# A change to a kernel

A Trainium2 kernel in raw Bass. Each change is traced through the code before it is run; then its result is given, and at the end why.

## The inputs

From the reference program:

~~~python
kernel_name = 'mk_adj_resnorm_d1_adj_r2_7bb461'
_drawn_inputs = setup_inputs
def setup_inputs(seed: int=0):
    np.random.seed(seed)
    _w = jnp.asarray
    def _rec_inputs():
        import jax
        import jax.numpy as jnp
        _gk = jax.random.key(seed)
        x = 7.22e-05 + 1 * jax.random.normal(jax.random.fold_in(_gk, 1), (16, 512, 512), jnp.float32)
        _w = (1.0 + jnp.arange(512, dtype=jnp.float32)) ** (-0.5)
        _w = _w / _w.mean()
        _pij = jnp.clip(0.0078125 * _w[:, None] * _w[None, :], 0.0, 1.0)
        _a = jax.random.uniform(jax.random.fold_in(_gk, 2), (512, 512)) < _pij
        _a = jnp.logical_or(_a, jnp.eye(512, dtype=bool))
        _af = _a.astype(jnp.float32)
        adj = _af
        return (x, adj)
    x, adj = _rec_inputs()
    def _L0_gnn_setup():
        import jax, jax.numpy as jnp
        import numpy as np
        EPS = 1e-08
        def _row_stochastic_causal(A, causal_mask):
            A = A * causal_mask
            deg = jnp.maximum(A.sum(axis=-1, keepdims=True), EPS)
            return A / deg
        key = jax.random.key(seed)
        k = jax.random.split(key, 5)
        B, N, D = (4, 1024, 512)
        s = 1.0 / np.sqrt(D)
        h = jax.random.normal(k[0], (B, N, D), dtype=jnp.float32)
        W_lang = jax.random.normal(k[1], (D, D), dtype=jnp.float32) * s
        W_grav = jax.random.normal(k[2], (D, D), dtype=jnp.float32) * s
        W_V = jax.random.normal(k[3], (D, D), dtype=jnp.float32) * s
        W_O = jax.random.normal(k[4], (D, D), dtype=jnp.float32) * s
        causal_mask = jnp.tril(jnp.ones((N, N), dtype=jnp.float32))
        gate_logit = jnp.zeros((), jnp.float32)
        log_sigma = jnp.zeros((), jnp.float32)
        return {'h': h, 'causal_mask': causal_mask, 'W_lang': W_lang, 'W_grav': W_grav, 'W_V': W_V, 'W_O': W_O, 'gate_logit': gate_logit, 'log_sigma': log_sigma}
    _L0_gnn_all = _L0_gnn_setup()
    _L0_gnn_in = {k: v for k, v in _L0_gnn_all.items() if k in ('W_lang', 'W_grav', 'W_V', 'W_O', 'gate_logit', 'log_sigma')}
    del _L0_gnn_all
    return {'x': x, 'adj': adj, 'L0_gnn_W_lang': _L0_gnn_in['W_lang'], 'L0_gnn_W_grav': _L0_gnn_in['W_grav'], 'L0_gnn_W_V': _L0_gnn_in['W_V'], 'L0_gnn_W_O': _L0_gnn_in['W_O'], 'L0_gnn_gate_logit': _L0_gnn_in['gate_logit'], 'L0_gnn_log_sigma': _L0_gnn_in['log_sigma']}
def setup_inputs(seed=0):
    import zlib
    import numpy as np
    out = dict(_drawn_inputs(seed))
    spreads = {}
    factors = {}
    for name, (base, spread) in spreads.items():
        noise = np.random.default_rng([zlib.crc32(name.encode()), seed]).standard_normal(out[name].shape)
        drawn = base * np.exp(spread * noise) if base else spread * noise
        out[name] = jnp.asarray(drawn.astype(out[name].dtype))
    for name, factor in factors.items():
        out[name] = (out[name] * factor).astype(out[name].dtype)
    return out
~~~

## The kernel

This version passes the check below. Parts that the changes do not touch are left out, as marked.

~~~python
from contextlib import ExitStack
import concourse.bass as bass
from concourse import mybir
ALU = mybir.AluOpType
ACT = mybir.ActivationFunctionType
F32 = mybir.dt.float32
F32R = mybir.dt.float32r
P = 128
EPS_DEG = 1e-8
EPS_NORM = 1e-8
EPS_LN = 1e-5
RING = 4
Q = 32
WARM_UP = 10
G_BLOCKS = [(0, 1, 2), (1, 2, 3), (2, 3), (0, 3)]
OFF_BLOCKS = [(i, j) for i in range(4) for j in G_BLOCKS[i] if j != i]
START = [(kind, k) for k in range(4) for kind in ("xT", "wgT")] + [("wlT", k) for k in range(4)]
PROLOGUE = ([("zg", k) for k in range(4)] + [("zl", k) for k in range(3)] + [("wvo", k) for k in range(4)]
            + [("zl", 3)] + [("u", k) for k in range(4)])
BATCH = ([("zg", 1, 0), ("hsq", 0, 0), ("zg", 1, 1), ("zg", 1, 2), ("zg", 1, 3), ("zl", 1, 0), ("r", 0, 0),
          ("zl", 1, 1), ("zl", 1, 2), ("zl", 1, 3), ("u", 1, 0), ("u", 1, 1), ("u", 1, 2),
          ("u", 1, 3), ("out", 0, 0), ("out", 0, 1), ("out", 0, 2),
          ("out", 0, 3)])
LAST = (BATCH[:10]
        + [("u", 1, 0), ("kT", 0, 0), ("kT", 0, 1), ("out", 0, 0), ("hsq", 1, 0), ("kT", 0, 2), ("kT", 0, 3),
           ("out", 0, 1), ("out", 0, 2), ("r", 1, 0), ("u", 1, 1), ("u", 1, 2), ("u", 1, 3), ("kT", 1, 0),
           ("out", 0, 3), ("kT", 1, 1), ("out", 1, 0), ("kT", 1, 2), ("out", 1, 1), ("kT", 1, 3), ("out", 1, 2),
           ("out", 1, 3)])
SPLIT = ("zg", "zl", "u", "kT")
assert len(BATCH) % 2 == 0
def splits(tiles):
    return [t for t in tiles if t[0] in SPLIT]
class Stream:
    def __init__(self, names, tiles, split, first):
        self.place = {t: n for n, t in enumerate(names)}
        self.place_split = {t: n for n, t in enumerate(splits(names))}
        self.tiles, self.split, self.first = tiles, split, first
    def number(self, name):
        return self.tiles + self.place[name]
    def upto(self, name):
        return self.tiles + (self.place[name] + 1)
    def split_upto(self, name):
        return self.split + (self.place_split[name] + 1)
    def bank(self, name):
        return (self.first + self.place[name]) % RING
def graph_attention(nc, x, adj, w_lang, w_grav, w_v, w_o, gate_logit, log_sigma, out):
    B, N, D = x.shape
    T = N // P
    QN = P // Q
# ... lines 50 to 54 left out
    x_blocks = x.rearrange("b (c j) (k a i) -> b a j k c i", j=Q, k=T, i=Q)
    w_o_blocks = w_o.rearrange("(c j) (k a i) -> a j k c i", j=Q, k=T, i=Q)
    def natural(w):
        return w.rearrange("(t p) d -> p t d", p=P)
    with ExitStack() as ctx:
        def sb(name, shape, dt=F32):
            return ctx.enter_context(nc.sbuf_tensor(name, shape, dt))
        def sem(name):
            return ctx.enter_context(nc.semaphore(name))
        def hi_lo(name):
            return sb(name + "_hi", [P, T, D], F32R), sb(name + "_lo", [P, T, D], F32R)
        wgT, wlT, wvo = hi_lo("wgT"), hi_lo("wlT"), hi_lo("wvo")
        xT, zg, zl, kT = hi_lo("xT"), hi_lo("zg"), hi_lo("zl"), hi_lo("kT")
        u = [hi_lo("u_even"), hi_lo("u_odd")]
        xb = sb("xb", [P, T, N])
        whole = sb("whole", [P, 2, N])
        y = sb("y", [P, T, D])
        ag = sb("ag", [P, T, N])
        al = sb("al", [P, T, N])
        mask = sb("mask", [P, T, N])
        mask_r = sb("mask_r", [P, T, N])
        off = sb("off", [P, len(OFF_BLOCKS), P])
# ... lines 77 to 79 left out
        hsq = sb("hsq", [P, T])
        nsq = sb("nsq", [P, T])
# ... lines 82 to 102 left out
        g_bank = [ctx.enter_context(nc.psum_tensor(f"g_bank{i}", [P, N], F32)) for i in range(T)]
        ring = [ctx.enter_context(nc.psum_tensor(f"ring{i}", [P, N], F32)) for i in range(RING)]
        xb_loaded, y_loaded, stored = sem("xb_loaded"), sem("y_loaded"), sem("stored")
# ... lines 106 to 115 left out
        whole_transposed, whole_hi, whole_split = sem("whole_transposed"), sem("whole_hi"), sem("whole_split")
        stream_ready, hi_written, evacuated = sem("stream_ready"), sem("hi_written"), sem("evacuated")
        gg_rows, gg_diag, gg_off, gg_full = sem("gg_rows"), sem("gg_diag"), sem("gg_off"), sem("gg_full")
        gl_rows, gl_diag, gl_off, gl_full = sem("gl_rows"), sem("gl_diag"), sem("gl_off"), sem("gl_full")
# ... lines 120 to 123 left out
        al_masked, k_ready = sem("al_masked"), sem("k_ready")
        deg_step = sem("deg_step")
        DEG_G, DEG_ALL = 3, 7
        kT_turned, kT_hi_written, kT_split = sem("kT_turned"), sem("kT_hi_written"), sem("kT_split")
        bn_written, moments, var_ready, rstd_ready, y_done = (
            sem("bn_written"), sem("moments"), sem("var_ready"), sem("rstd_ready"), sem("y_done"))
        block = ctx.enter_context(nc.Block())
        def all_batches(engine, batch, last_two):
            per, per_split = len(BATCH), len(splits(BATCH))
            with engine.Fori(0, (B - 2) // 2) as pair:
                for parity in range(2):
                    b = pair * 2 + parity
                    batch(b, parity, Stream(BATCH, b * per + n_pro, b * per_split + n_pro, parity * per % RING))
            b = B - 2
            last_two(b, Stream(LAST, b * per + n_pro, b * per_split + n_pro, 0))
        @block.sync
        def _(sp):
            def load_blocks(tile, blocks, loaded):
                for a in range(QN):
                    sp.dma_start(tile[a * Q:(a + 1) * Q, :, :].rearrange("j k (c i) -> j k c i", i=Q),
                                 blocks[a]).then_inc(loaded, 16)
            def store_rows(b, rows=y):
                for i in range(T):
                    sp.wait_ge(y_done, b * T + (i + 1))
                    sp.dma_start(out_rows[b][i], rows[:, i, :]).then_inc(stored, 16)
            def load_residual(b):
                sp.wait_ge(stored, b * (16 * T))
                sp.dma_start(y[:, :, :], x_rows[b]).then_inc(y_loaded, 16)
            for k in range(T):
                sp.dma_start(y[:, :, k * P:(k + 1) * P], x_rows[0][:, :, k * P:(k + 1) * P])\
                    .then_inc(x0_loaded[k], 16)
            sp.dma_start(wl_nat[:, :, :], natural(w_lang)).then_inc(wl_loaded, 16)
            sp.dma_start(wv_nat[:, :, :], natural(w_v)).then_inc(wv_loaded, 16)
            load_blocks(wo_blocks, w_o_blocks, wo_loaded)
            sp.dma_start(gate_in, gate_logit.to_broadcast([P, 1])).then_inc(scalars_loaded, 16)
            sp.dma_start(sig_in, log_sigma.to_broadcast([P, 1])).then_inc(scalars_loaded, 16)
            sp.dma_start(mask[:, :, :], natural(adj)).then_inc(adj_loaded, 16)
            sp.wait_ge(wv_split, T)
            load_blocks(xb, x_blocks[1], xb_loaded)
            def batch(b, parity, stream):
                sp.wait_ge(whole_transposed, b * T + 2 * T)
                load_blocks(xb, x_blocks[b + 2], xb_loaded)
                store_rows(b)
                load_residual(b + 1)
            def last_two(b, stream):
                sp.wait_ge(whole_transposed, b * T + 2 * T)
                sp.dma_start(y_last[:, :, :], x_rows[b + 1]).then_inc(y_last_loaded, 16)
                store_rows(b)
                store_rows(b + 1, y_last)
            all_batches(sp, batch, last_two)
            sp.wait_ge(stored, 16 * T * B)
        @block.tensor
        def _(pe):
            def claim_bank(n):
                if not isinstance(n, int) or n >= RING:
                    pe.wait_ge(evacuated, n - (RING - 1))
            def transposed(bank, blocks):
                for j, blk in enumerate(blocks):
                    last = nc.tensor.transpose(bank[:, j * P:(j + 1) * P], blk, ident[:, :])
                return last
# ... lines 184 to 188 left out
            def product(psum, left, right):
                for k in range(T):
                    last = product_step(psum, left, right, k)
                return last
            def column_block(pair, i):
                return lambda k: tuple(t[:, k, i * P:(i + 1) * P] for t in pair)
            def whole_row(pair):
                return lambda k: tuple(t[:, k, :] for t in pair)
            def project(bank, kind, i):
                if kind == "zg":
                    last = product(bank[:, :], column_block(wgT, i), whole_row(xT))
                elif kind == "zl":
                    last = product(bank[:, :], column_block(wlT, i), whole_row(xT))
                else:
                    last = product(bank[:, :], column_block(xT, i), whole_row(wvo))
                last.then_inc(stream_ready, 1)
# ... lines 205 to 211 left out
            def mirror(full):
                for s, (i, j) in enumerate(OFF_BLOCKS):
                    last = nc.tensor.transpose(g_bank[j][:, i * P:(i + 1) * P], off[:, s, :], ident[:, :])
                last.then_inc(full, 1)
# ... lines 216 to 262 left out
            class Steps:
                def __init__(self, b, stream):
                    self.b, self.stream = b, stream
                def begin(self, name):
                    claim_bank(self.stream.number(name))
                    return ring[self.stream.bank(name)]
                def gram_g(self, db, row_tiles=range(T)):
                    for i in row_tiles:
                        gram_row(zg, i, gg_rows)
                def gram_l(self, db):
                    for i in range(T):
                        pe.wait_ge(exp_arg, (self.b + db) * T + (i + 1))
                        gram_row(zl, i, gl_rows)
                def mirror_g(self, db):
                    pe.wait_ge(gg_off, (self.b + db) * T + T)
                    mirror(gg_full)
                    pe.wait_ge(hsq_widened, (self.b + db) + 1)
                    self.column_as_rows("hsq", db, hsq_wide)
                def mirror_l(self, db):
                    pe.wait_ge(gl_off, (self.b + db) * T + T)
                    mirror(gl_full)
                def r_as_rows(self, db):
                    pe.wait_ge(r_widened, (self.b + db) + 1)
                    self.column_as_rows("r", db, r_wide)
                def column_as_rows(self, kind, db, wide):
                    bank = self.begin((kind, db, 0))
                    nc.tensor.transpose(bank[:, 0:P], wide[:, :, :].rearrange("p s t -> p (s t)"), ident[:, :])\
                        .then_inc(stream_ready, 1)
                def project(self, kind, i):
                    bank = self.begin((kind, 1, i))
                    if (kind, i) == ("zg", 0):
                        pe.wait_ge(whole_split, self.b * T + 2 * T)
                    project(bank, kind, i)
                def transpose_k(self, db, i):
                    bank = self.begin(("kT", db, i))
                    pe.wait_ge(k_ready, (self.b + db) * T + (i + 1))
                    transposed(bank, [al[:, i, j * P:(j + 1) * P] for j in range(T)]).then_inc(stream_ready, 1)
                def transpose_whole_k(self):
                    for i in range(T):
                        pe.wait_ge(k_ready, self.b * T + (i + 1))
                        transposed(g_bank[i], [al[:, i, j * P:(j + 1) * P] for j in range(T)]).then_inc(kT_turned, 1)
                def aggregate(self, db, i, parity):
                    bank = self.begin(("out", db, i))
                    if ("kT", db, i) in self.stream.place:
                        pe.wait_ge(evacuated, self.stream.upto(("kT", db, i)))
                    else:
                        pe.wait_ge(kT_split, self.b * T + (i + 1))
                    kT_i = [t[:, i, :].rearrange("p (k n) -> p k n", n=P) for t in kT]
                    product(bank[:, :], lambda k: tuple(t[:, k, :] for t in kT_i), whole_row(u[parity]))\
                        .then_inc(stream_ready, 1)
            def batch(b, parity, stream):
                s = Steps(b, stream)
                s.gram_g(0)
                s.project("zg", 0)
                s.mirror_g(0)
                for i in range(1, T):
                    s.project("zg", i)
                s.gram_l(0)
                s.project("zl", 0)
                s.mirror_l(0)
                s.r_as_rows(0)
                for i in range(1, T):
                    s.project("zl", i)
                for i in range(3):
                    s.project("u", i)
                s.transpose_whole_k()
                s.project("u", 3)
                for i in range(T):
                    s.aggregate(0, i, parity)
            def last_two(b, stream):
                s = Steps(b, stream)
                s.gram_g(0)
                s.project("zg", 0)
                s.mirror_g(0)
                for i in range(1, T):
                    s.project("zg", i)
                s.gram_l(0)
                s.project("zl", 0)
                s.mirror_l(0)
                s.r_as_rows(0)
                for i in range(1, T):
                    s.project("zl", i)
                s.project("u", 0)
                pe.wait_ge(evacuated, stream.upto(("zg", 1, T - 1)))
                pe.wait_ge(al_masked, b * T + T)
                s.gram_g(1, range(T - 1))
                s.transpose_k(0, 0)
                s.gram_g(1, [T - 1])
                s.transpose_k(0, 1)
                s.aggregate(0, 0, 0)
                s.mirror_g(1)
                s.transpose_k(0, 2)
                s.transpose_k(0, 3)
                s.aggregate(0, 1, 0)
                s.gram_l(1)
                s.aggregate(0, 2, 0)
                s.r_as_rows(1)
                s.mirror_l(1)
                s.project("u", 1)
                s.project("u", 2)
                s.project("u", 3)
                s.transpose_k(1, 0)
                s.aggregate(0, 3, 0)
                s.transpose_k(1, 1)
                pe.wait_ge(evacuated, stream.upto(("u", 1, T - 1)))
                for i in range(T):
                    s.aggregate(1, i, 1)
                    if i + 2 < T:
                        s.transpose_k(1, i + 2)
            all_batches(pe, batch, last_two)
        @block.scalar
        def _(act):
# ... lines 375 to 379 left out
            def split_hi(bank, ready, pair, i):
                act.wait_ge(stream_ready, ready)
                nc.scalar.activation(pair[0][:, i, :], bank[:, :], ACT.Copy).then_inc(hi_written, 1)
            def whole_hi_part(b, k, pair):
                act.wait_ge(whole_transposed, b * T + (k + 1))
                nc.scalar.activation(pair[0][:, k, :], whole[:, k % 2, :], ACT.Copy).then_inc(whole_hi, 1)
# ... lines 386 to 404 left out
            class Steps:
                def __init__(self, b, stream):
                    self.b, self.stream = b, stream
                def hi(self, kind, db, i, pair):
                    name = (kind, db, i)
                    split_hi(ring[self.stream.bank(name)], self.stream.upto(name), pair, i)
                def hi_k(self, i):
                    act.wait_ge(kT_turned, self.b * T + (i + 1))
                    nc.scalar.activation(kT[0][:, i, :], g_bank[i][:, :], ACT.Copy).then_inc(kT_hi_written, 1)
                def copy_off(self, db, diag_read, done, row_tiles=range(T)):
                    for i in row_tiles:
                        mine = [s for s, (a, _) in enumerate(OFF_BLOCKS) if a == i]
                        j0 = OFF_BLOCKS[mine[0]][1]
                        act.wait_ge(diag_read, (self.b + db) * T + (i + 1))
                        nc.scalar.activation(off[:, mine[0]:mine[-1] + 1, :],
                                             g_bank[i][:, j0 * P:(j0 + len(mine)) * P]
                                             .rearrange("p (c n) -> p c n", n=P), ACT.Copy).then_inc(done, 1)
                def widen(self, db, ready, count, col, wide, done):
                    act.wait_ge(ready, count)
                    nc.scalar.activation(wide[:, :, :], col[:, :].unsqueeze(1).to_broadcast([P, P // T, T]),
                                         ACT.Copy).then_inc(done, 1)
                def widen_hsq(self, db):
                    self.widen(db, gg_diag, (self.b + db) * T + T, hsq, hsq_wide, hsq_widened)
                def widen_r(self, db):
                    self.widen(db, r_ready, (self.b + db) + 1, r, r_wide, r_widened)
                def exp(self, db, i):
                    act.wait_ge(exp_arg, (self.b + db) * T + (i + 1))
                    nc.scalar.activation(ag[:, i, :], ag[:, i, :], ACT.Exp, scale=inv_sigma2).then_inc(exp_done, 1)
                def scale_ag(self, db):
                    act.wait_ge(deg_step, (self.b + db) * DEG_ALL + DEG_G)
                    for i in range(T):
                        nc.scalar.activation(ag[:, i, :], ag[:, i, :], ACT.Copy, scale=scale_g[:, i:i + 1])\
                            .then_inc(ag_scaled, 1)
            def until_zl(s):
                s.copy_off(0, gg_diag, gg_off)
                s.widen_hsq(0)
                s.hi("zg", 1, 0, zg)
                s.exp(0, 0)
                s.hi("zg", 1, 1, zg)
                s.exp(0, 1)
                s.exp(0, 2)
                s.hi("zg", 1, 2, zg)
                s.exp(0, 3)
                s.hi("zg", 1, 3, zg)
                s.copy_off(0, gl_diag, gl_off)
                s.widen_r(0)
                s.hi("zl", 1, 0, zl)
                s.hi("zl", 1, 1, zl)
                s.scale_ag(0)
                s.hi("zl", 1, 2, zl)
                s.hi("zl", 1, 3, zl)
            def batch(b, parity, stream):
                s = Steps(b, stream)
                until_zl(s)
                for i in range(3):
                    s.hi("u", 1, i, u[1 - parity])
                for i in range(T):
                    s.hi_k(i)
                s.hi("u", 1, 3, u[1 - parity])
                for k in range(T):
                    whole_hi_part(b + 2, k, xT)
            def last_two(b, stream):
                s = Steps(b, stream)
                until_zl(s)
                s.hi("u", 1, 0, u[1])
                s.copy_off(1, gg_diag, gg_off, range(T - 1))
                s.hi("kT", 0, 0, kT)
                s.copy_off(1, gg_diag, gg_off, [T - 1])
                s.widen_hsq(1)
                s.hi("kT", 0, 1, kT)
                s.hi("kT", 0, 2, kT)
                s.hi("kT", 0, 3, kT)
                for i in range(T):
                    s.exp(1, i)
                s.copy_off(1, gl_diag, gl_off)
                s.widen_r(1)
                s.scale_ag(1)
                s.hi("u", 1, 1, u[1])
                s.hi("u", 1, 2, u[1])
                s.hi("u", 1, 3, u[1])
                s.hi("kT", 1, 0, kT)
                for i in range(1, T):
                    s.hi("kT", 1, i, kT)
            all_batches(act, batch, last_two)
        @block.vector
        def _(dve):
            def split_lo(bank, hi_count, pair, i):
                dve.wait_ge(hi_written, hi_count)
                nc.vector.tensor_tensor(pair[1][:, i, :], bank[:, :], pair[0][:, i, :].bitcast(F32),
                                        ALU.subtract).then_inc(evacuated, 1)
# ... lines 495 to 500 left out
            def whole_lo_part(b, k, pair):
                dve.wait_ge(whole_hi, b * T + (k + 1))
                nc.vector.tensor_tensor(pair[1][:, k, :], whole[:, k % 2, :], pair[0][:, k, :].bitcast(F32),
                                        ALU.subtract).then_inc(whole_split, 1)
            def x_transpose(b, k):
                if k == 0:
                    dve.wait_ge(xb_loaded, b * (16 * QN))
                whole_transpose(b, k, xb)
# ... lines 509 to 543 left out
            class Steps:
                def __init__(self, b, stream):
                    self.b, self.stream = b, stream
                def rows(self, db, i):
                    return (self.b + db) * T + (i + 1)
                def lo(self, kind, db, i, pair):
                    name = (kind, db, i)
                    split_lo(ring[self.stream.bank(name)], self.stream.split_upto(name), pair, i)
                def lo_k(self, i):
                    dve.wait_ge(kT_hi_written, self.rows(0, i))
                    nc.vector.tensor_tensor(kT[1][:, i, :], g_bank[i][:, :], kT[0][:, i, :].bitcast(F32),
                                            ALU.subtract).then_inc(kT_split, 1)
                def diagonals(self, db, rows_done, factor, col, done, row_tiles=range(T)):
                    for i in row_tiles:
                        dve.wait_ge(rows_done, self.rows(db, i))
                        nc.vector.scalar_tensor_tensor(
                            out=diag_out[:, i, :], in0=g_bank[i][:, i * P:(i + 1) * P], scalar=factor,
                            in1=ident[:, :], op0=ALU.mult, op1=ALU.mult, accum_out=col[:, i:i + 1])\
                            .then_inc(done, 1)
                def repeat_row(self, kind, db):
                    bank = ring[self.stream.bank((kind, db, 0))]
                    dve.wait_ge(stream_ready, self.stream.upto((kind, db, 0)))
                    nc.vector.memset(wait_carrier[:, ("hsq", "r").index(kind)], 0.0)
                    for t in range(T):
                        last = nc.vector.stream_shuffle(row[:, t * P:(t + 1) * P], bank[:, 0:P], [t] * Q)
                    last.then_inc(evacuated, 1)
                def exponent(self, db, i):
                    nc.vector.scalar_tensor_tensor(
                        out=ag[:, i, :], in0=g_bank[i][:, :], scalar=hsq[:, i:i + 1], in1=row[:, :],
                        op0=ALU.subtract, op1=ALU.subtract).then_inc(exp_arg, 1)
                def exponents_row(self, db):
                    self.repeat_row("hsq", db)
                    dve.wait_ge(gg_full, (self.b + db) + 1)
                    dve.wait_ge(evacuated, self.stream.upto(("hsq", db, 0)))
                def mask_ag(self, db, i):
                    dve.wait_ge(exp_done, self.rows(db, i))
                    nc.vector.scalar_tensor_tensor(
                        out=ag[:, i, :], in0=ag[:, i, :], scalar=1.0, in1=mask[:, i, :],
                        op0=ALU.min, op1=ALU.mult, accum_out=sum_g[:, i:i + 1]).then_inc(ag_masked, 1)
                def scale_of_ag(self, db):
                    dve.wait_ge(ag_masked, self.rows(db, T - 1))
                    step = (self.b + db) * DEG_ALL
                    nc.vector.tensor_scalar_max(deg[:, 0, :], sum_g[:, :], EPS_DEG).then_inc(deg_step, 1)
                    dve.wait_ge(deg_step, step + 1)
                    nc.vector.reciprocal(deg[:, 1, :], deg[:, 0, :]).then_inc(deg_step, 1)
                    dve.wait_ge(deg_step, step + 2)
                    nc.vector.tensor_scalar_mul(scale_g[:, :], deg[:, 1, :], w_g).then_inc(deg_step, 1)
                def clamp_norms(self, db):
                    dve.wait_ge(gl_diag, self.rows(db, T - 1))
                    nc.vector.tensor_scalar_max(nsq_max[:, :], nsq[:, :], EPS_NORM * EPS_NORM)\
                        .then_inc(r_clamped, 1)
                def scale_first_mask(self, db):
                    dve.wait_ge(evacuated, self.stream.upto(("r", db, 0)))
                    nc.vector.tensor_tensor(mask_r[:, 0, :], mask[:, 0, :], row[:, :], ALU.mult)\
                        .then_inc(first_mask_r_ready, 1)
                def mask_al(self, db, i):
                    if i == 0:
                        dve.wait_ge(gl_full, (self.b + db) + 1)
                    if db == 0:
                        dve.wait_ge(mask_r_ready, self.rows(0, i))
                    elif i == 0:
                        dve.wait_ge(first_mask_r_ready, 1)
                    else:
                        dve.wait_ge(mask_r_ready, (self.b + db) * T + i)
                    nc.vector.scalar_tensor_tensor(
                        out=al[:, i, :], in0=g_bank[i][:, :], scalar=0.0, in1=mask_r[:, i, :],
                        op0=ALU.max, op1=ALU.mult, accum_out=sum_l[:, i:i + 1]).then_inc(al_masked, 1)
                def scale_of_al(self, db, first=0, end=T, earlier=0):
                    dve.wait_ge(al_masked, self.rows(db, end - 1))
                    step = (self.b + db) * DEG_ALL + (earlier * (DEG_ALL - DEG_G))
                    c = slice(first, end)
                    nc.vector.tensor_tensor(deg[:, 2, c], sum_l[:, c], r[:, c], ALU.mult).then_inc(deg_step, 1)
                    dve.wait_ge(deg_step, step + 4)
                    nc.vector.tensor_scalar_max(deg[:, 3, c], deg[:, 2, c], EPS_DEG).then_inc(deg_step, 1)
                    dve.wait_ge(deg_step, step + 5)
                    nc.vector.reciprocal(deg[:, 4, c], deg[:, 3, c]).then_inc(deg_step, 1)
                    dve.wait_ge(deg_step, step + 6)
                    nc.vector.scalar_tensor_tensor(out=scale_l[:, c], in0=deg[:, 4, c], scalar=w_l, in1=r[:, c],
                                                   op0=ALU.mult, op1=ALU.mult).then_inc(deg_step, 1)
                    dve.wait_ge(deg_step, step + 7)
                def combine(self, db, i):
                    dve.wait_ge(ag_scaled, self.rows(db, i))
                    nc.vector.scalar_tensor_tensor(
                        out=al[:, i, :], in0=al[:, i, :], scalar=scale_l[:, i:i + 1], in1=ag[:, i, :],
                        op0=ALU.mult, op1=ALU.add).then_inc(k_ready, 1)
                def y(self, db):
                    return y_last if db else y
                def residual(self, db, i):
                    name, y_b = ("out", db, i), self.y(db)
                    if i == 0:
                        if db:
                            dve.wait_ge(y_last_loaded, 16)
                        else:
                            dve.wait_ge(y_loaded, self.b * 16)
                    dve.wait_ge(stream_ready, self.stream.upto(name))
                    nc.vector.tensor_tensor(y_b[:, i, :], ring[self.stream.bank(name)][:, :], y_b[:, i, :], ALU.add)\
                        .then_inc(evacuated, 1)
                def row_sums(self, db, i):
                    y_b = self.y(db)
                    dve.wait_ge(evacuated, self.stream.upto(("out", db, i)))
                    nc.vector.bn_stats(bn[:, i, :], y_b[:, i, :]).then_inc(bn_written, 1)
                def statistics(self, db, i):
                    dve.wait_ge(mask_ready, 1)
                    dve.wait_ge(bn_written, self.rows(db, i))
                    nc.vector.bn_aggr(mv[:, i, :], bn[:, i, :]).then_inc(moments, 1)
                    dve.wait_ge(moments, self.rows(db, i))
                    nc.vector.tensor_scalar_add(var_eps[:, i:i + 1], mv[:, i, 1:2], EPS_LN).then_inc(var_ready, 1)
                def normalise(self, db, i):
                    dve.wait_ge(rstd_ready, self.rows(db, i))
                    nc.vector.tensor_scalar(self.y(db)[:, i, :], self.y(db)[:, i, :], mv[:, i, 0:1], rstd[:, i:i + 1],
                                            ALU.subtract, ALU.mult).then_inc(y_done, 1)
            def until_zl(s):
                s.diagonals(0, gg_rows, 0.5, hsq, gg_diag)
                s.lo("zg", 1, 0, zg)
                s.exponents_row(0)
                for i in range(T):
                    s.exponent(0, i)
                s.lo("zg", 1, 1, zg)
                s.mask_ag(0, 0)
                s.mask_ag(0, 1)
                s.lo("zg", 1, 2, zg)
                s.mask_ag(0, 2)
                s.lo("zg", 1, 3, zg)
                s.mask_ag(0, 3)
                s.scale_of_ag(0)
                s.diagonals(0, gl_rows, 1.0, nsq, gl_diag)
                s.clamp_norms(0)
                s.lo("zl", 1, 0, zl)
                s.repeat_row("r", 0)
                s.lo("zl", 1, 1, zl)
                s.lo("zl", 1, 2, zl)
                s.mask_al(0, 0)
                s.mask_al(0, 1)
                s.lo("zl", 1, 3, zl)
                s.mask_al(0, 2)
                s.mask_al(0, 3)
                s.scale_of_al(0)
            def batch(b, parity, stream):
                s = Steps(b, stream)
                u_next = u[1 - parity]
                until_zl(s)
                s.lo("u", 1, 0, u_next)
                s.combine(0, 0)
                s.combine(0, 1)
                s.lo("u", 1, 1, u_next)
                s.combine(0, 2)
                s.combine(0, 3)
                s.lo("u", 1, 2, u_next)
                for i in range(T):
                    s.lo_k(i)
                s.lo("u", 1, 3, u_next)
                x_transpose(b + 2, 0)
                for i in range(T):
                    if i + 1 < T:
                        x_transpose(b + 2, i + 1)
                    whole_lo_part(b + 2, i, xT)
                    s.residual(0, i)
                    s.row_sums(0, i)
                    s.statistics(0, i)
                    if i:
                        s.normalise(0, i - 1)
                s.normalise(0, T - 1)
            def last_two(b, stream):
                s = Steps(b, stream)
                until_zl(s)
                s.lo("u", 1, 0, u[1])
                for i in range(T):
                    s.combine(0, i)
                s.diagonals(1, gg_rows, 0.5, hsq, gg_diag, range(T - 1))
# ... lines 713 to 788 left out
            def inverse_norms(b):
                pool.wait_ge(r_clamped, b + 1)
                nc.gpsimd.tensor_tensor(r[:, :], nsq_max[:, :], neg_half[:, :], ALU.pow).then_inc(r_ready, 1)
# ... lines 792 to 801 left out
            def batch(b, parity, stream):
                inverse_norms(b)
                scale_mask(stream, 0)
                inverse_deviations(b)
            def last_two(b, stream):
                inverse_norms(b)
                scale_mask(stream, 0)
                inverse_deviations(b, range(2))
                inverse_norms(b + 1)
                scale_mask(stream, 1, first=1)
                inverse_deviations(b, [2, 3])
                inverse_deviations(b + 1)
            all_batches(pool, batch, last_two)
_INS = ["x", "adj", "L0_gnn_W_lang", "L0_gnn_W_grav", "L0_gnn_W_V", "L0_gnn_W_O", "L0_gnn_gate_logit",
        "L0_gnn_log_sigma"]
def kernel(**inputs):
# ... lines 818 to 823 left out
    for name in _INS:
# ... lines 825 to 828 left out
        args.append(nc.dram_tensor(f"in_{name}_dram", a.shape, _mybir.dt.from_np(a.dtype), kind="ExternalInput").ap())
    shape = arrays["in_x_dram"].shape
    args.append(nc.dram_tensor("out_0_dram", shape, _mybir.dt.float32, kind="ExternalOutput").ap())
# ... lines 832 to 835 left out
~~~

## The check

Each version is built for the chip and then run in the instruction-level simulator with its race detector on. The run must end, and the outputs must be finite and agree with the reference within bounds. A version can fail by a data race, a semaphore race, a deadlock, NaN or inf, wrong values, a read of memory that it has not written, or a refusal by the build. The simulator fills memory that was never written with NaN and refuses most reads of bytes that still belong to an earlier tile.

## Change 1, to the kernel above

~~~diff
--- before.py
+++ after.py
@@ -18,16 +18,14 @@
 PROLOGUE = ([("zg", k) for k in range(4)] + [("zl", k) for k in range(3)] + [("wvo", k) for k in range(4)]
             + [("zl", 3)] + [("u", k) for k in range(4)])
 BATCH = ([("zg", 1, 0), ("hsq", 0, 0), ("zg", 1, 1), ("zg", 1, 2), ("zg", 1, 3), ("zl", 1, 0), ("r", 0, 0),
-          ("zl", 1, 1), ("zl", 1, 2), ("zl", 1, 3), ("u", 1, 0), ("u", 1, 1), ("u", 1, 2),
-          ("u", 1, 3), ("out", 0, 0), ("out", 0, 1), ("out", 0, 2),
-          ("out", 0, 3)])
+          ("zl", 1, 1), ("zl", 1, 2), ("zl", 1, 3), ("u", 1, 0), ("u", 1, 1), ("u", 1, 2), ("u", 1, 3)]
+         + [("out", 0, i) for i in range(4)])
 LAST = (BATCH[:10]
         + [("u", 1, 0), ("kT", 0, 0), ("kT", 0, 1), ("out", 0, 0), ("hsq", 1, 0), ("kT", 0, 2), ("kT", 0, 3),
            ("out", 0, 1), ("out", 0, 2), ("r", 1, 0), ("u", 1, 1), ("u", 1, 2), ("u", 1, 3), ("kT", 1, 0),
            ("out", 0, 3), ("kT", 1, 1), ("out", 1, 0), ("kT", 1, 2), ("out", 1, 1), ("kT", 1, 3), ("out", 1, 2),
            ("out", 1, 3)])
 SPLIT = ("zg", "zl", "u", "kT")
-assert len(BATCH) % 2 == 0
 def splits(tiles):
     return [t for t in tiles if t[0] in SPLIT]
 class Stream:
@@ -124,9 +122,20 @@
         al_masked, k_ready = sem("al_masked"), sem("k_ready")
         deg_step = sem("deg_step")
         DEG_G, DEG_ALL = 3, 7
-        kT_turned, kT_hi_written, kT_split = sem("kT_turned"), sem("kT_hi_written"), sem("kT_split")
         bn_written, moments, var_ready, rstd_ready, y_done = (
             sem("bn_written"), sem("moments"), sem("var_ready"), sem("rstd_ready"), sem("y_done"))
+        k_blocks = sem("k_blocks")
+        kT_hi_written = sem("kT_hi_written")
+        kT_split = sem("kT_split")
+        off_stored = sem("off_stored")
+        off_loaded = sem("off_loaded")
+        k_turned = nc.dram_tensor("k_turned", [T, P, N], F32).ap()
+        k_by_part = k_turned.rearrange("t (b j) (d r) -> t d j b r", j=Q, d=QN)
+        k_stored = [sem(f"k_stored{i}") for i in range(T)]
+        k_loaded = [sem(f"k_loaded{i}") for i in range(T)]
+        off_turned = nc.dram_tensor("off_turned", [2, P, len(OFF_BLOCKS) * P], F32).ap()
+        off_by_part = off_turned.rearrange("g (b j) (d r) -> g d j b r", j=Q, d=QN)
+        off_wide = off[:, :, :].rearrange("p s n -> p (s n)")
         block = ctx.enter_context(nc.Block())
         def all_batches(engine, batch, last_two):
             per, per_split = len(BATCH), len(splits(BATCH))
@@ -160,17 +169,51 @@
             sp.dma_start(mask[:, :, :], natural(adj)).then_inc(adj_loaded, 16)
             sp.wait_ge(wv_split, T)
             load_blocks(xb, x_blocks[1], xb_loaded)
-            def batch(b, parity, stream):
-                sp.wait_ge(whole_transposed, b * T + 2 * T)
-                load_blocks(xb, x_blocks[b + 2], xb_loaded)
+            def turn_off(which, b, rows_done):
+                g = ("g", "l").index(which)
+                sp.wait_ge(rows_done, b * T + T)
+                sp.dma_start(off_turned[g], off_wide).then_inc(off_stored, 16)
+                sp.wait_ge(off_stored, b * 32 + (g + 1) * 16)
+                for d in range(QN):
+                    sp.dma_start(off_wide[d * Q:(d + 1) * Q, :].rearrange("j (b r) -> j b r", b=QN),
+                                 off_by_part[g, d]).then_inc(off_loaded, 16)
+            def turn_k(b):
+                for i in range(T):
+                    sp.wait_ge(k_blocks, b * T + (i + 1))
+                    sp.dma_start(k_turned[i], ag[:, i, :]).then_inc(k_stored[i], 16)
+                    if i:
+                        fetch_k(b, i - 1)
+                fetch_k(b, T - 1)
+            def fetch_k(b, i):
+                sp.wait_ge(k_stored[i], b * 16 + 16)
+                for d in range(QN):
+                    sp.dma_start(al[d * Q:(d + 1) * Q, i, :].rearrange("j (b r) -> j b r", b=QN),
+                                 k_by_part[i, d]).then_inc(k_loaded[i], 16)
+            def load_x(b):
+                sp.wait_ge(whole_transposed, b * T)
+                load_blocks(xb, x_blocks[b], xb_loaded)
+            def turns(b, residual=True):
+                turn_off("g", b, gg_off)
+                if residual:
+                    load_residual(b)
+                turn_off("l", b, gl_off)
+                turn_k(b)
+            def batch(b):
+                load_x(b + 3)
                 store_rows(b)
-                load_residual(b + 1)
+                turns(b + 1)
             def last_two(b, stream):
                 sp.wait_ge(whole_transposed, b * T + 2 * T)
                 sp.dma_start(y_last[:, :, :], x_rows[b + 1]).then_inc(y_last_loaded, 16)
                 store_rows(b)
                 store_rows(b + 1, y_last)
-            all_batches(sp, batch, last_two)
+            load_x(2)
+            turns(0, residual=False)
+            with sp.Fori(0, B - 3) as step:
+                batch(step)
+            store_rows(B - 3)
+            load_residual(B - 2)
+            last_two(B - 2, None)
             sp.wait_ge(stored, 16 * T * B)
         @block.tensor
         def _(pe):
@@ -276,6 +319,8 @@
                 def mirror_g(self, db):
                     pe.wait_ge(gg_off, (self.b + db) * T + T)
                     mirror(gg_full)
+                    self.hsq_as_rows(db)
+                def hsq_as_rows(self, db):
                     pe.wait_ge(hsq_widened, (self.b + db) + 1)
                     self.column_as_rows("hsq", db, hsq_wide)
                 def mirror_l(self, db):
@@ -297,16 +342,12 @@
                     bank = self.begin(("kT", db, i))
                     pe.wait_ge(k_ready, (self.b + db) * T + (i + 1))
                     transposed(bank, [al[:, i, j * P:(j + 1) * P] for j in range(T)]).then_inc(stream_ready, 1)
-                def transpose_whole_k(self):
-                    for i in range(T):
-                        pe.wait_ge(k_ready, self.b * T + (i + 1))
-                        transposed(g_bank[i], [al[:, i, j * P:(j + 1) * P] for j in range(T)]).then_inc(kT_turned, 1)
-                def aggregate(self, db, i, parity):
+                def aggregate(self, db, i, parity, by_dma=False):
                     bank = self.begin(("out", db, i))
-                    if ("kT", db, i) in self.stream.place:
+                    if by_dma:
+                        pe.wait_ge(kT_split, self.b * T + (i + 1))
+                    else:
                         pe.wait_ge(evacuated, self.stream.upto(("kT", db, i)))
-                    else:
-                        pe.wait_ge(kT_split, self.b * T + (i + 1))
                     kT_i = [t[:, i, :].rearrange("p (k n) -> p k n", n=P) for t in kT]
                     product(bank[:, :], lambda k: tuple(t[:, k, :] for t in kT_i), whole_row(u[parity]))\
                         .then_inc(stream_ready, 1)
@@ -314,21 +355,18 @@
                 s = Steps(b, stream)
                 s.gram_g(0)
                 s.project("zg", 0)
-                s.mirror_g(0)
+                s.hsq_as_rows(0)
                 for i in range(1, T):
                     s.project("zg", i)
                 s.gram_l(0)
                 s.project("zl", 0)
-                s.mirror_l(0)
                 s.r_as_rows(0)
                 for i in range(1, T):
                     s.project("zl", i)
-                for i in range(3):
+                for i in range(T):
                     s.project("u", i)
-                s.transpose_whole_k()
-                s.project("u", 3)
-                for i in range(T):
-                    s.aggregate(0, i, parity)
+                for i in range(T):
+                    s.aggregate(0, i, parity, by_dma=True)
             def last_two(b, stream):
                 s = Steps(b, stream)
                 s.gram_g(0)
@@ -409,8 +447,10 @@
                     name = (kind, db, i)
                     split_hi(ring[self.stream.bank(name)], self.stream.upto(name), pair, i)
                 def hi_k(self, i):
-                    act.wait_ge(kT_turned, self.b * T + (i + 1))
-                    nc.scalar.activation(kT[0][:, i, :], g_bank[i][:, :], ACT.Copy).then_inc(kT_hi_written, 1)
+                    act.wait_ge(k_loaded[i], self.b * (16 * QN) + 16 * QN)
+                    nc.scalar.activation(kT[0][:, i, :].rearrange("p (k b i) -> p k b i", k=T, i=Q),
+                                         al[:, i, :].rearrange("p (b k i) -> p k b i", k=T, i=Q), ACT.Copy)\
+                        .then_inc(kT_hi_written, 1)
                 def copy_off(self, db, diag_read, done, row_tiles=range(T)):
                     for i in row_tiles:
                         mine = [s for s, (a, _) in enumerate(OFF_BLOCKS) if a == i]
@@ -419,6 +459,16 @@
                         nc.scalar.activation(off[:, mine[0]:mine[-1] + 1, :],
                                              g_bank[i][:, j0 * P:(j0 + len(mine)) * P]
                                              .rearrange("p (c n) -> p c n", n=P), ACT.Copy).then_inc(done, 1)
+                def copy_mirrors(self, which, done):
+                    act.wait_ge(off_loaded, self.b * (32 * QN) + (16 * QN) * (("g", "l").index(which) + 1))
+                    mirrored = off_wide.rearrange("p (b s i) -> p s b i", b=QN, i=Q)
+                    for j in (1, 2, 3, 0):
+                        mine = [s for s, (_, c) in enumerate(OFF_BLOCKS) if c == j]
+                        i0 = OFF_BLOCKS[mine[0]][0]
+                        last = nc.scalar.activation(
+                            g_bank[j][:, i0 * P:(i0 + len(mine)) * P].rearrange("p (s b i) -> p s b i", b=QN, i=Q),
+                            mirrored[:, mine[0]:mine[-1] + 1, :, :], ACT.Copy)
+                    last.then_inc(done, 1)
                 def widen(self, db, ready, count, col, wide, done):
                     act.wait_ge(ready, count)
                     nc.scalar.activation(wide[:, :, :], col[:, :].unsqueeze(1).to_broadcast([P, P // T, T]),
@@ -435,34 +485,42 @@
                     for i in range(T):
                         nc.scalar.activation(ag[:, i, :], ag[:, i, :], ACT.Copy, scale=scale_g[:, i:i + 1])\
                             .then_inc(ag_scaled, 1)
-            def until_zl(s):
-                s.copy_off(0, gg_diag, gg_off)
+            def until_zl(s, by_dma=False):
+                if not by_dma:
+                    s.copy_off(0, gg_diag, gg_off)
                 s.widen_hsq(0)
                 s.hi("zg", 1, 0, zg)
+                if by_dma:
+                    s.copy_mirrors("g", gg_full)
+                s.hi("zg", 1, 1, zg)
                 s.exp(0, 0)
-                s.hi("zg", 1, 1, zg)
                 s.exp(0, 1)
                 s.exp(0, 2)
                 s.hi("zg", 1, 2, zg)
                 s.exp(0, 3)
                 s.hi("zg", 1, 3, zg)
-                s.copy_off(0, gl_diag, gl_off)
+                if not by_dma:
+                    s.copy_off(0, gl_diag, gl_off)
                 s.widen_r(0)
                 s.hi("zl", 1, 0, zl)
+                if by_dma:
+                    s.copy_mirrors("l", gl_full)
                 s.hi("zl", 1, 1, zl)
                 s.scale_ag(0)
                 s.hi("zl", 1, 2, zl)
                 s.hi("zl", 1, 3, zl)
             def batch(b, parity, stream):
                 s = Steps(b, stream)
-                until_zl(s)
+                until_zl(s, by_dma=True)
                 for i in range(3):
                     s.hi("u", 1, i, u[1 - parity])
-                for i in range(T):
-                    s.hi_k(i)
+                s.hi_k(0)
                 s.hi("u", 1, 3, u[1 - parity])
+                s.hi_k(1)
                 for k in range(T):
                     whole_hi_part(b + 2, k, xT)
+                    if k + 2 < T:
+                        s.hi_k(k + 2)
             def last_two(b, stream):
                 s = Steps(b, stream)
                 until_zl(s)
@@ -549,17 +607,19 @@
                 def lo(self, kind, db, i, pair):
                     name = (kind, db, i)
                     split_lo(ring[self.stream.bank(name)], self.stream.split_upto(name), pair, i)
-                def lo_k(self, i):
-                    dve.wait_ge(kT_hi_written, self.rows(0, i))
-                    nc.vector.tensor_tensor(kT[1][:, i, :], g_bank[i][:, :], kT[0][:, i, :].bitcast(F32),
-                                            ALU.subtract).then_inc(kT_split, 1)
-                def diagonals(self, db, rows_done, factor, col, done, row_tiles=range(T)):
+                def diagonals(self, db, rows_done, factor, col, done, row_tiles=range(T), turned=None):
                     for i in row_tiles:
                         dve.wait_ge(rows_done, self.rows(db, i))
                         nc.vector.scalar_tensor_tensor(
                             out=diag_out[:, i, :], in0=g_bank[i][:, i * P:(i + 1) * P], scalar=factor,
                             in1=ident[:, :], op0=ALU.mult, op1=ALU.mult, accum_out=col[:, i:i + 1])\
                             .then_inc(done, 1)
+                        if turned is not None:
+                            mine = [s for s, (a, _) in enumerate(OFF_BLOCKS) if a == i]
+                            j0 = OFF_BLOCKS[mine[0]][1]
+                            nc.vector.transpose(
+                                off_wide.rearrange("p (d s i) -> p s d i", d=QN, i=Q)[:, mine[0]:mine[-1] + 1],
+                                g_bank[i][:, j0 * P:(j0 + len(mine)) * P]).then_inc(turned, 1)
                 def repeat_row(self, kind, db):
                     bank = ring[self.stream.bank((kind, db, 0))]
                     dve.wait_ge(stream_ready, self.stream.upto((kind, db, 0)))
@@ -573,6 +633,8 @@
                         op0=ALU.subtract, op1=ALU.subtract).then_inc(exp_arg, 1)
                 def exponents_row(self, db):
                     self.repeat_row("hsq", db)
+                    self.exponents_full(db)
+                def exponents_full(self, db):
                     dve.wait_ge(gg_full, (self.b + db) + 1)
                     dve.wait_ge(evacuated, self.stream.upto(("hsq", db, 0)))
                 def mask_ag(self, db, i):
@@ -626,6 +688,16 @@
                     nc.vector.scalar_tensor_tensor(
                         out=al[:, i, :], in0=al[:, i, :], scalar=scale_l[:, i:i + 1], in1=ag[:, i, :],
                         op0=ALU.mult, op1=ALU.add).then_inc(k_ready, 1)
+                def turn_k(self, i):
+                    dve.wait_ge(k_ready, self.rows(0, i))
+                    nc.vector.transpose(ag[:, i, :].rearrange("p (d k i) -> p k d i", d=QN, i=Q), al[:, i, :])\
+                        .then_inc(k_blocks, 1)
+                def lo_k(self, i):
+                    dve.wait_ge(kT_hi_written, self.rows(0, i))
+                    nc.vector.tensor_tensor(kT[1][:, i, :].rearrange("p (k b i) -> p k b i", k=T, i=Q),
+                                            al[:, i, :].rearrange("p (b k i) -> p k b i", k=T, i=Q),
+                                            kT[0][:, i, :].bitcast(F32).rearrange("p (k b i) -> p k b i", k=T, i=Q),
+                                            ALU.subtract).then_inc(kT_split, 1)
                 def y(self, db):
                     return y_last if db else y
                 def residual(self, db, i):
@@ -652,13 +724,14 @@
                     dve.wait_ge(rstd_ready, self.rows(db, i))
                     nc.vector.tensor_scalar(self.y(db)[:, i, :], self.y(db)[:, i, :], mv[:, i, 0:1], rstd[:, i:i + 1],
                                             ALU.subtract, ALU.mult).then_inc(y_done, 1)
-            def until_zl(s):
-                s.diagonals(0, gg_rows, 0.5, hsq, gg_diag)
+            def until_zl(s, by_dma=False):
+                s.diagonals(0, gg_rows, 0.5, hsq, gg_diag, turned=gg_off if by_dma else None)
                 s.lo("zg", 1, 0, zg)
-                s.exponents_row(0)
+                s.repeat_row("hsq", 0)
+                s.lo("zg", 1, 1, zg)
+                s.exponents_full(0)
                 for i in range(T):
                     s.exponent(0, i)
-                s.lo("zg", 1, 1, zg)
                 s.mask_ag(0, 0)
                 s.mask_ag(0, 1)
                 s.lo("zg", 1, 2, zg)
@@ -666,39 +739,45 @@
                 s.lo("zg", 1, 3, zg)
                 s.mask_ag(0, 3)
                 s.scale_of_ag(0)
-                s.diagonals(0, gl_rows, 1.0, nsq, gl_diag)
+                s.diagonals(0, gl_rows, 1.0, nsq, gl_diag, turned=gl_off if by_dma else None)
                 s.clamp_norms(0)
                 s.lo("zl", 1, 0, zl)
                 s.repeat_row("r", 0)
                 s.lo("zl", 1, 1, zl)
-                s.lo("zl", 1, 2, zl)
                 s.mask_al(0, 0)
                 s.mask_al(0, 1)
-                s.lo("zl", 1, 3, zl)
+                s.lo("zl", 1, 2, zl)
                 s.mask_al(0, 2)
                 s.mask_al(0, 3)
                 s.scale_of_al(0)
             def batch(b, parity, stream):
                 s = Steps(b, stream)
                 u_next = u[1 - parity]
-                until_zl(s)
+                until_zl(s, by_dma=True)
+                s.combine(0, 0)
+                s.lo("zl", 1, 3, zl)
+                s.turn_k(0)
+                s.combine(0, 1)
                 s.lo("u", 1, 0, u_next)
-                s.combine(0, 0)
-                s.combine(0, 1)
-                s.lo("u", 1, 1, u_next)
+                s.turn_k(1)
                 s.combine(0, 2)
                 s.combine(0, 3)
+                s.turn_k(2)
+                s.turn_k(3)
+                s.lo("u", 1, 1, u_next)
                 s.lo("u", 1, 2, u_next)
-                for i in range(T):
-                    s.lo_k(i)
+                s.lo_k(0)
+                x_transpose(b + 2, 0)
                 s.lo("u", 1, 3, u_next)
-                x_transpose(b + 2, 0)
+                s.lo_k(1)
                 for i in range(T):
                     if i + 1 < T:
                         x_transpose(b + 2, i + 1)
                     whole_lo_part(b + 2, i, xT)
                     s.residual(0, i)
                     s.row_sums(0, i)
+                    if i + 2 < T:
+                        s.lo_k(i + 2)
                     s.statistics(0, i)
                     if i:
                         s.normalise(0, i - 1)
@@ -706,6 +785,7 @@
             def last_two(b, stream):
                 s = Steps(b, stream)
                 until_zl(s)
+                s.lo("zl", 1, 3, zl)
                 s.lo("u", 1, 0, u[1])
                 for i in range(T):
                     s.combine(0, i)
~~~

### Trace

1. The diff, in order.
   - `BATCH` is rewritten with the same 18 names, and the even-length assert goes.
   - `kT_turned` goes. `k_blocks`, `off_stored`, `off_loaded`, `k_stored[i]`, `k_loaded[i]` and the DRAM tensors `k_turned` and `off_turned` arrive.
   - SP gets `turn_off`, `turn_k`, `fetch_k`, `load_x` and a one-batch loop.
   - PE drops the mirrors and K transposes in `batch`.
   - ACT gets `copy_mirrors` (SBUF `off` to `g_bank`), and `hi_k` now reads `al`.
   - DVE writes block transposes into `off` and `ag`. `lo_k` reads `al`, and the evacuations of zg1, zl2, zl3 and u move.

2. Loop coverage with B=16. Other engines run `batch` for b=0..13 and then `last_two(14)`. SP runs `load_x(2)` and `turns(0)`, then steps 0..12 with `load_x(3..15)`, `store_rows(0..12)` and `turns(1..13)`, then `store_rows(13)`, `load_residual(14)` and `last_two(14)`. Each batch 0..13 gets one turn, and each x block 2..15 one load.

3. Does SP block at the start? `load_x(2)` waits for `whole_transposed` 8. PE's `zg 0` of batch 0 waits for `whole_split` 8, and no printed DVE line of batch 0 transposes x(1), so it belongs to the DVE prologue. In step b, `load_x(b+3)` waits for (b+3)*4, reached by `x_transpose(b + 2, 3)` in DVE batch b. That needs x(b+2), loaded before `turns(b)`, and K(b), turned inside `turns(b)`. Both precede the wait on SP.

4. `off` layout. `OFF_BLOCKS` is (0,1),(0,2),(1,2),(1,3),(2,3),(3,0). The DVE transpose is per 32x32 block, as the Trainium skill states under VectorE's transpose paths. With output view `"p (d s i) -> p s d i"`, off[32b+r, 192d+32s+i] = M_s[32b+i, 32d+r]. The reload puts row 32b+j, columns 192d.., at partition 32d+j, columns 192b... So off[32d+j, 192b+32s+i] = M_s[32b+i, 32d+j]. `mirrored` has order s, b, i, which is the full transpose.

5. Target columns of `copy_mirrors`: j=1 takes s=0, i0=0; j=2 takes s=1,2, i0=0; j=3 takes s=3,4, i0=1; j=0 takes s=5, i0=3. PE rows hold blocks (0,1,2), (1,2,3), (2,3), (0,3). The union fills all four blocks in every bank.

6. PSUM conflict between ACT's mirror writes and DVE or PE? ACT waits for `off_loaded` b*128+64 for g. Those loads follow `off_stored`, which follows `gg_off` b*4+4, signalled by DVE's transposes after the diagonals. DVE reads full rows only after `gg_full`, placed on ACT's last copy in a FIFO queue. PE's `gram_l` waits for `exp_arg`. The l side ends with `gl_full`, and PE's next `gram_g` follows aggregates that waited for `kT_split`, behind `mask_al` on DVE. No overlap remains.

7. Reuse of `off`. The l transposes come after DVE's `gg_full` wait, hence after ACT read the g copy. The next g transposes come after `gl_full`. In `last_two` ACT writes `off` itself, after its own earlier reads and `off_loaded`. The DRAM scratch is overwritten only along the same chain.

8. K layout. `turn_k` gives ag[32b+r, 128d+32k+i] = K[32b+i, 128k+32d+r]. The fetch gives al[32d+j, 128b+32k+i] = K[32b+i, 128k+32d+j]. `hi_k` and `lo_k` write kT[p, 128k+32b+i], which equals K[n, 128k+p] with n=32b+i. That is what `aggregate` splits by `"p (k n) -> p k n"`.

9. Are `ag` and `al` overwritten too early? `turn_k(i)` waits for `k_ready` of row i, so `combine` has finished reading `ag`. SP stores `ag` after `k_blocks` b*4+i+1, and fetches into `al` after `k_stored[i]` b*16+16, when the transpose has read `al`. The next `exponent` is behind four `lo_k` calls, each waiting for `kT_hi_written`, hence `k_loaded` and `k_stored`. The same waits put ACT's reads of `al` before the next `mask_al`.

10. `kT` lost the PE wait `kT_turned`. What orders `hi_k(0)` after the earlier batch's aggregates? ACT first passes `hi("u", 1, 2, ...)`, whose `stream_ready` comes from a PE product issued after them, and matmuls complete in program order. For b=0 there is no previous reader of that kind.

11. Ring order. DVE evacuates zg0, hsq, zg1, zg2, zg3, zl0, r, zl1, zl2, zl3, u0..u3, out0..3: the order of `BATCH`. `hi_written` order on ACT is the same. Late zl3: PE's u2 is place 12 and needs 9 evacuations, through zl2; u3 needs 10. DVE reaches `lo("zl", 1, 3)` after `combine(0, 0)`, which needs only `ag_scaled`, and ACT issues `scale_ag` before hi zl2.

12. Cycles in the tail. ACT: u0..u2, hi_k0, u3, hi_k1, whole 0, hi_k2, whole 1, hi_k3, whole 2, whole 3. DVE: lo u2, lo_k0, x0, lo u3, lo_k1, x1, whole_lo0, residual 0, lo_k2, x2, whole_lo1, residual 1, lo_k3. Each residual i needs `kT_split` i+1, already issued before it. SP's `turn_k` needs only the four DVE transposes, all before lo u1. `whole_transpose` is left out; the x(k) order it sees is unchanged.

13. Head of the batch. ACT places the g mirrors after hi zg0 and before hi zg1. DVE does lo zg0, repeats hsq, then lo zg1, then waits for `gg_full`. PE's hsq needs `hsq_widened` and the evacuation of its ring bank. For l, ACT mirrors before hi zl1 and DVE waits for `gl_full` only after lo zl1. No wait closes back. In `last_two` PE issues mirror_g before zg1, and its `gg_off` comes from `copy_off` at ACT's head, so that path runs too.

14. Residual data. SP does `turn_off("g", b+1)` before `load_residual(b+1)`. The g turn needs only DVE diagonals, ahead of residuals. `y_loaded` totals b*16 for batch b, and batch 0 skips it. Batch 14 gets its load before `last_two`.

15. Shared semaphores. `off_loaded` and `k_loaded[i]` are awaited only at full multiples of 64, and the next group starts after that wait through the chain. `gg_off` changes incrementer from DVE to ACT at batch 14, after DVE's counts were consumed. `gg_full` moves from ACT to PE likewise.

16. Legality. ACT writes fp32 to PSUM, allowed; DVE reads PSUM as fp32; DMA touches SBUF and DRAM only. DMA partitions sit in dim 0. `nc.vector.transpose` has a flat input and an output view with three free dims of equal element count. The Trainium skill does not say whether the builder wants equal ranks; this stays the one open risk.

17. Weighing. Layouts, counts and reuse close. The riskiest new access is the DMA write of `al[:, i, :]` while compute proceeds, closed by `sp.wait_ge(k_blocks, ...)` before and `act.wait_ge(k_loaded[i], ...)` after. The forecast is a pass, with a smaller chance of a refusal over the transpose's view.

Verdict before the run: it passes the check (chance of passing: 80 in 100).

### Result

The version passed the check. It also gave the right result on a Trainium2 chip.

## Why change 1 passed

A near version deadlocked:

~~~text
DeadlockException: Deadlock detected!
simulate(): machine quiescent with 65 timeline(s) still parked — deadlock:
  core 0 I-1437: parked on SemWait { wait: SyncWait { sync_type: semaphore, id: 149, ant_name: Some("exp_arg"), wait_mode: sem_ge_imm, wait_value: Some(57), wait_reg: None }, receive_overhead_ns: 29 }
  core 0 I-1455: parked on DeviceA
~~~

From that version to this one:

~~~diff
--- before.py
+++ after.py
@@ -493,8 +493,6 @@
                 if by_dma:
                     s.copy_mirrors("g", gg_full)
-                    s.hi("zg", 1, 1, zg)
+                s.hi("zg", 1, 1, zg)
                 s.exp(0, 0)
-                if not by_dma:
-                    s.hi("zg", 1, 1, zg)
                 s.exp(0, 1)
                 s.exp(0, 2)
~~~

The easiest place to break is `until_zl`, which `batch` and `last_two` share. Change 1 moves DVE's `s.lo("zg", 1, 1, zg)` ahead of `exponents_full` and every `s.exponent(0, i)`, for both callers. That subtraction waits on `hi_written`, so ACT must issue `s.hi("zg", 1, 1, zg)` before `s.exp(0, 0)`, whose `exp_arg` count comes from the first exponent. The passing version does so unconditionally.

The near version kept the early `hi` only under `by_dma` and left the other caller with `exp(0, 0)` first. `last_two` calls `until_zl(s)` without `by_dma`, at b = 14. There ACT waits for `exp_arg` at 14*4+1 = 57, the value in the message. DVE's exponent stands behind `lo("zg", 1, 1)`, whose `hi` stands behind that ACT wait. PE's `gram_l(0)` waits for the same count, and the message names no engine. It prints only the `exp_arg` side; the DVE side follows from the code, which the repair leaves unchanged.

The kernel before the change also had `exp(0, 0)` first, but its DVE ran the exponents before `lo("zg", 1, 1)`, which kept it free of the cycle. The deciding rule comes from the code, with the skill's strict FIFO for ScalarE and VectorE: two in-order queues must issue crossing pairs in compatible order. This version also gave the right result on a chip; no chip run of the near version is shown.

The trace in hindsight. Steps 11 and 12 come nearest to deciding the case for `batch`, by laying the ACT and DVE orders side by side. Step 13 does this for the head and sees DVE's early zg1 evacuation, but for `last_two` it checks only `mirror_g` and `gg_off`. It never states that ACT's `s.hi("zg", 1, 1, zg)` now precedes `s.exp(0, 0)` there, which is the order the near version breaks, so the pass rests on incomplete reasons. Step 17 names the DMA into `al` as the riskiest access; its two waits do close that. The result settles step 16's doubt: the build accepts the flat input with the split output view in `nc.vector.transpose`. Steps 3 and 12 leaned on the unseen DVE prologue and `whole_transpose`.

To carry over. When an evacuation is moved ahead of other work on one in-order queue inside a helper with a mode flag, check for every caller and flag value that the queue feeding it issues its half before any wait on the work that was overtaken.
